# A change to a kernel

A Trainium2 kernel in raw Bass. Each change is traced through the code before it is run; then its result is given, and at the end why.

## The inputs

The reference program's inputs, by name, type and shape:

~~~text
L0_attn_x: float32 [4, 512, 512]
L0_attn_Wq: float32 [512, 512]
L0_attn_bq: float32 [512]
L0_attn_Wk: float32 [512, 512]
L0_attn_bk: float32 [512]
L0_attn_Wv: float32 [512, 512]
L0_attn_bv: float32 [512]
L0_attn_Wo: float32 [512, 512]
L0_attn_bo: float32 [512]
L0_ffn_gate_cp: float32 [8134]
L0_ffn_up_cp: float32 [8134]
L0_ffn_down_cp: float32 [8134]
~~~

## The kernel

This version passes the check below. Parts that the changes do not touch are left out, as marked.

~~~python
import math
from contextlib import ExitStack
import numpy as np
import concourse.bass as bass
from concourse import mybir
F32 = mybir.dt.float32
F32R = mybir.dt.float32r
F16 = mybir.dt.float16
BF16 = mybir.dt.bfloat16
U8 = mybir.dt.uint8
U32 = mybir.dt.uint32
ALU = mybir.AluOpType
ACT = mybir.ActivationFunctionType
AX_X = mybir.AxisListType.X
P = 128
B, S, D = 4, 512, 512
H, HD = 16, 32
INTER = 2048
KC = D // P
HPC = P // HD
QT = S // P
# ... lines 22 to 26 left out
ZR = P // 2
MOM = 20
# ... lines 29 to 34 left out
OFF = [0, 128, 384, 768]
PROBS = 1280
# ... lines 37 to 55 left out
def blend_shifted(at, step):
    out = np.zeros((4, 4, len(at)))
    for m in range(4):
        for d in range(m + 1):
            out[:, d] += CATMULL[:, m, None] * math.comb(m, d) * at ** (m - d) * step**d
# ... lines 61 to 70 left out
def weight_plan():
# ... lines 72 to 86 left out
    for g in range(NG):
        of, cols = 1 + g // 4, slice(g % 4 * P, (g % 4 + 1) * P)
        first = seg2[rows[g], 0]
        for p, (lo, hi) in enumerate(pieces(g)):
# ... lines 91 to 95 left out
            at = t2[rows[g], 0] + mid * delta - s
            poly = blend_shifted(at, SCALE * delta)
# ... lines 98 to 120 left out
def shape_constants():
# ... lines 122 to 137 left out
    key = np.arange(S)
    dist = np.broadcast_to((key - (S - 1)).astype(np.float32), (P, S)).copy()
    dist[(key[None, :] - (S - P)) > np.arange(P)[:, None]] = MASKED
# ... lines 141 to 144 left out
    zeros = np.zeros((P, 2 * B * (XT_ROWS - D) * S // P), np.float32)
    return {"c_basis": factor, "c_phase": np.concatenate([moments, pieces_of, zeros], axis=1),
            "c_mask": mask.reshape(P, -1).view(np.uint32), "c_dist": dist, "c_ident": np.eye(P, dtype=np.float32), "c_scale": scale.astype(np.float32)}
# ... lines 148 to 157 left out
def later(b):
    return not isinstance(b, int) or b > 0
# ... lines 160 to 163 left out
def build_kernel(nc, x, wq, wk, wv, wo, bq, bk, bv, bo, cpts, c_factor, c_bases, c_mask, c_dist, c_ident, c_scale,
# ... lines 165 to 169 left out
    xt_d = nc.dram_tensor("xt_scratch", (B * 2, XT_ROWS, S), F32, kind="Internal").ap()
    mom_d = nc.dram_tensor("moment_scratch", (B * 2, NG, MOM, S), F32, kind="Internal").ap()
# ... lines 172 to 174 left out
    with ExitStack() as outer:
        def sems(ctx, *names):
            return [ctx.enter_context(nc.semaphore(n)) for n in names]
        psum = [outer.enter_context(nc.psum_tensor(f"bank{i}", [P, 512], F32)) for i in range(8)]
# ... lines 179 to 181 left out
        chunk_room = lambda name, at: nc.alloc_sbuf_tensor_at(name, [P, 4, 512], F32, offset=w_at + at * KB)
        factor = {c: chunk_room(f"factor{c}", at) for c, at in ((0, 16), (1, 0), (2, 8), (3, 48))}
        taps = {c: chunk_room(f"taps{c}", at) for c, at in ((0, 48), (1, 32), (2, 40), (3, 56), (4, 24))}
        bm_early = nc.alloc_sbuf_tensor_at("bm_early", [P, len(BM_PAIRS), 2, P], F32R, offset=w_at + 16 * KB)
        xt_room = outer.enter_context(nc.sbuf_tensor("xt_room", [P, 2, KC, S], F32R))
        v_room = outer.enter_context(nc.sbuf_tensor("v_room", [P, QT, D], F32))
        mask = v_room[:].rearrange("p a n -> p (a n)").bitcast(U8).rearrange("p (g n) -> p g n", g=NG)
        res_st = sems(outer, *[f"res_st{t}" for t in range(QT)])
        xt_st, pad_st, bases_st, mask_ld, bme_ld, xt_ld = sems(outer, "xt_st", "pad_st", "bases_st", "mask_ld",
                                                               "bme_ld", "xt_ld")
        chunk_ld = sems(outer, *[f"chunk_ld{c}" for c in range(CHUNKS)])
        made = sems(outer, *[f"made{c}" for c in range(CHUNKS)])
        made_hi = sems(outer, *[f"made_hi{c}" for c in range(CHUNKS)])
        made_lo = sems(outer, *[f"made_lo{c}" for c in range(CHUNKS)])
        dup_ld = sems(outer, *[f"dup_ld{c}" for c in range(CHUNKS)])
        bd_ld = sems(outer, "bd_ld0", "bd_ld1")
        mom_sv = sems(outer, "mom_sv0", "mom_sv1")
        z_ld = sems(outer, *[f"z_ld{g}" for g in range(NG)])
        zm_ld = sems(outer, *[f"zm_ld{q}" for q in range(4)])
        stored = (res_st, xt_st)
        base = aligned(nc)
        room = lambda name, shape, dt, at: nc.alloc_sbuf_tensor_at(name, shape, dt, offset=base + int(at * KB))
# ... lines 204 to 206 left out
        z = room("z", [P, NG, S], F32R, 42)
        coef = room("coef", [P, 2, 512], F32R, 74.25)
        in_lo = [room("in_lo0", [P, S], F32R, 78.25), room("in_lo1", [P, S], F32R, 40)]
# ... lines 210 to 233 left out
        def load_windows(sp, t, g):
            b = BATCHES[t]
            for e in range(2):
                rows = bass.AP(xt_d.tensor, ((2 * b + e) * XT_ROWS + 8 * g) * S, [[S, WIN], [WIN_STEP * S, 4], [1, S]])
                at = e * ZR + MOM
                sp.dma_start(z[at:at + 4 * WIN, g, :].bitcast(F32), rows).then_inc(z_ld[g], 16)
# ... lines 240 to 286 left out
            sp.dma_start(pad, c_zero.rearrange("(a k) n -> a k n", a=2 * B)).then_inc(pad_st, 16)
        first, projected = attention(nc, outer, sems, psum, w_room, v_room, xt_room, stored, lay_out,
                  (wq, wk, wv, wo), bq, bk, bv, c_dist, c_ident, c_scale, x_t, xt_d, mid_d, base,
                  (load_basis, load_chunk, load_factor, load_taps, load_turned, load_mask, load_pieces, load_windows,
                   load_moments, copy_across),
                  (taps_op, taps_high, taps_low), bm_early, (bme_ld, pad_st, mom_sv), mom_d)
        then = ffn(nc, outer, sems, psum, w_room, v_room, xt_room, w_at, stored, mask, factor, taps, bm_early,
            (mask_ld, made, made_lo, dup_ld, bd_ld, mom_sv, z_ld, zm_ld, chunk_ld, xt_ld),
            (wgu_hi, wgu_lo, bd, z, coef, in_lo), base, (load_turned, load_pieces, load_windows, load_moments, copy_across),
            (taps_op, taps_high, taps_low), cpts, c_factor, moment_d, piece_d, xt_d, mom_d, mid_d, bo, out_t,
                   projected)
        block = outer.enter_context(nc.Block())
        @block.tensor
        def _(pe):
            first[0](pe)
            then[0](pe)
        @block.vector
        def _(dve):
            first[1](dve)
            then[1](dve)
        @block.scalar
        def _(act):
            first[2](act)
            then[2](act)
        @block.gpsimd
        def _(pool):
            first[3](pool)
            then[3](pool)
        @block.sync
        def _(sp):
            first[4](sp)
            then[4](sp)
HALF = H // 2
UNITS = {0: [("k", 1)], 1: [("q", 2)], 2: [("o", 0)], 3: [("k", 2)], 4: [("o", 1)], 5: [("o", 2)], 6: [("o", 3)],
         7: [("q", 3)], 8: [("k", 3)], 11: [("v", 0), ("q", 0)], 12: [("k", 0)], 13: [("v", 1), ("q", 1)],
         14: [("v", 2)], 15: [("v", 3)]}
TURNS = {2: [("c", 3)], 7: [("c", 0)], 9: [("x", 0), ("x", 1)], 10: [("x", 2), ("x", 3)], 11: [("c", 1)],
         15: [("c", 2)]}
SPLITS = {13: [(0, 0)], 14: [(0, 1)], 1: [(0, 2)], 2: [(0, 3)], 4: [(1, 0)], 5: [(1, 1)], 6: [(1, 2)], 7: [(1, 3)]}
FIRST_UNITS = {0: [("q", 1)], 1: [("k", 1)], 2: [("q", 2)], 3: [("k", 2)], 7: [("q", 3)]}
FIRST_SPLITS = {0: [(0, 2)], 1: [(0, 3)]}
def slope(h):
    return 2.0 ** (-8.0 / H * (h + 1))
def place(key, s):
    kind, n = key
    if s < HALF:
        return -1 if kind == "o" or key == ("c", 3) else 0
    return 1 if kind in "xv" or (kind in "qk" and n < 2) else 0
def units_at(b, s, carry):
    return FIRST_UNITS.get(s, []) if not later(b) and s < HALF else active(UNITS, s, carry)
def splits_at(b, s):
    return (SPLITS if later(b) or s > 2 else FIRST_SPLITS).get(s, [])
def steps_keys(steps, before=True):
    return [key for s in steps for key in UNITS.get(s, []) + TURNS.get(s, []) if before or place(key, s) == 0]
W_PIECES = 8
W_ROOMS = 7
STACK = 16 * ROLES
PJ_FIRST = [("x", t) for t in range(QT)] + [("q", 0), ("k", 0)] + [("v", t) for t in range(QT)] + [("q", 1)] + (
    steps_keys(range(HALF), before=False))
PJ_BODY = steps_keys([*range(HALF, H), *range(HALF)])
PJ_BODY_ENDS = list(PJ_BODY)
PJ_BODY_ENDS.remove(("o", 0))
PJ_BODY_ENDS.insert(PJ_BODY_ENDS.index(("c", 3)) + 1, ("o", 0))
MOMENTS = {12: 0, 13: 1, 14: 2}
PJ_LAST = [("k", 3), ("c", 1), ("m", 0), ("m", 1), ("m", 2), ("c", 2), ("o", 0), ("o", 1), ("c", 3), ("o", 2), ("o", 3)]
PJ_LAST_ENDS = [("k", 3), ("c", 1), ("m", 0), ("m", 1), ("m", 2), ("c", 2), ("c", 3)] + [("o", t) for t in range(QT)]
CARRIED = [("k", 3)] + [("c", c) for c in range(1, KC)] + [("o", t) for t in range(QT)] + [
    ("m", m) for m in range(3)]
def pj_before(key, b, body=PJ_BODY, at_end=PJ_LAST):
    if not later(b) and key in PJ_FIRST:
        return 0, PJ_FIRST.index(key)
    n = at_end.index(key) if key in CARRIED and b == B - 1 else body.index(key)
# ... lines 359 to 365 stand in the diff
def back(b, s, n):
    if s - n >= H:
        return None
    if s - n >= 0:
        return b, s - n
    return (b - 1, s - n + H) if later(b) else None
def active(table, s, carry):
    return [key for key in table.get(s, []) if carry or place(key, s) == 0]
def attention(nc, ctx, sems, psum, w_room, v_room, xt_room, stored, lay_out, weights, bq, bk, bv,
              c_dist, c_ident, c_scale, x_t, xt_d, mid_d, base, loads, blends, bm_early, early, mom_d):
    (load_basis, load_chunk, load_factor, load_taps, load_turned, load_mask, load_pieces, load_windows,
     load_moments, copy_across) = loads
    taps_op, taps_high, taps_low = blends
    bme_ld, pad_st, mom_sv = early
    sb = lambda n, s, dt: ctx.enter_context(nc.sbuf_tensor(n, s, dt))
    w_hi, w_lo = w_room[:, 0], w_room[:, 1]
    q_stack = sb("q_stack", [3 * HD, 2, HPC, S], F32R)
    k_stack = sb("k_stack", [3 * HD, 2, HPC, S], F32R)
    work = sb("work", [P, 3 * 2 * PROBS], F32)
    v_parts = sb("v_parts", [P, QT, H, VALUES], BF16)
    dist = sb("dist", [P, S], F32)
    bv_all = sb("bv_all", [P, D], F32)
    qk_full = sb("qk_full", [P, S], F32)
    assert aligned(nc) == base + 80 * 1024 + 256
    parts = sb("parts", [P, 4, S], F32R)
    ctx_sb = sb("ctx_sb", [P, 2, QT, P], F32)
    ctx_t = sb("ctx_t", [P, 2, KC, S], F32R)
    x_in = sb("x_in", [P, QT, D], F32)
    xt_hi, xt_lo = xt_room[:, 0], xt_room[:, 1]
    ident = sb("ident", [P, P], F32)
    ident16 = sb("ident16", [P, P], F16)
    b_qk = sb("b_qk", [P, 2, KC], F32)
    q_scale = sb("q_scale", [P, KC], F32)
    b_scaled = sb("b_scaled", [P, KC], F32)
    warm = sb("warm", [1, 1], F32)
    v_full = v_room
    ctx_tmp = sb("ctx_tmp", [P, 2, QT, HD], F32)
    stats = sb("stats", [P, QT, 6], F32)
    meanvar = sb("meanvar", [P, QT, 2], F32)
    varp = sb("varp", [P, QT], F32)
    rstd = sb("rstd", [P, QT], F32)
    shift = sb("shift", [P, QT], F32)
    minus_half = sb("minus_half", [P, QT], F32)
    neg_max = sb("neg_max", [P, 2, QT], F32)
    inv_sum = sb("inv_sum", [P, 2, QT], F32)
    probs = work[:, 0:2 * PROBS].rearrange("p (s n) -> p s n", s=2)
    probs16 = work[:, 2 * PROBS:4 * PROBS].bitcast(F16).rearrange("p (s e n) -> p s e n", s=2, e=2)
# ... lines 413 to 424 stand in the diff
    res_st, xt_st = stored
    (ident_ld, const_ld, dist_ld, wh_ready, wl_ready, wl_pool, small_set,
     pj_full, ln_stats, ln_mv, ln_var, rstd_ready, shift_ready, xn_ready, xh_ready,
     full_ready, ql_ready, v_rest, v_mid, vh_ready, v_done, s_full, t_done, p_ready, hi_ready,
     lo_ready, pt_full, av_full, av_read, ctx_ready, ch_ready) = sems(
        ctx, "ident_ld", "const_ld", "dist_ld", "wh_ready", "wl_ready", "wl_pool", "small_set", "pj_full", "ln_stats", "ln_mv",
        "ln_var", "rstd_ready", "shift_ready", "xn_ready", "xh_ready", "full_ready", "ql_ready", "v_rest", "v_mid",
        "vh_ready", "v_done", "s_full", "t_done", "p_ready", "p_hi_ready", "p_lo_ready",
        "pt_full", "av_full", "av_read", "ctx_ready", "ch_ready")
    mom_hi, = sems(ctx, "first_mom_hi")
    def w_piece(w, n):
        m, half = divmod(n, 2)
        return w[:, m, 2 * half:2 * half + 2, :]
    def attention_tensor(pe):
        def turn_x(b, t):
            bank, used = pj_use(("x", t), b)
            if later(b) or used:
                pe.wait_ge(pj_free[bank], used)
            pe.wait_ge(xn_ready, QT * b + t + 1)
            if not later(b) and t == 0:
                pe.wait_ge(ident_ld, 16)
            for c in range(KC):
                mm = pe.transpose(pj_bank[bank][:, c * P:(c + 1) * P], x_in[:, t, c * P:(c + 1) * P],
                                  ident[:])
            mm.then_inc(pj_full, 1)
        def product(bank, pairs, some):
            n = len(pairs)
            mm = None
            for k in some:
                l_hi, l_lo, r_hi, r_lo = pairs[k]
                pe.matmul(bank[:, :], l_hi, r_hi, start=(k == 0), stop=False)
                pe.matmul(bank[:, :], l_hi, r_lo, start=False, stop=False)
                mm = pe.matmul(bank[:, :], l_lo, r_hi, start=False, stop=(k == n - 1))
            if some[-1] == n - 1:
                mm.then_inc(pj_full, 1)
        def first_qk(name):
            bank, used = pj_use((name, 0), 0)
            m = "qk".index(name)
            pe.wait_ge(pj_free[bank], used)
            if m == 0:
                x_bank, x_used = pj_use(("x", QT - 1), 0)
                pe.wait_ge(pj_free[x_bank], x_used + 1)
            out = pj_bank[bank]
            for k in range(KC):
                if k % 2 == 0:
                    pe.wait_ge(wh_ready, 2 * m + k // 2 + 1)
                pe.matmul(out[:, :], w_hi[:, m, k, 0:P], xt_hi[:, k, :], start=(k == 0), stop=False)
                pe.matmul(out[:, :], w_hi[:, m, k, 0:P], xt_lo[:, k, :], start=False, stop=False)
            for k in range(KC):
                if k % 2 == 0:
                    pe.wait_ge(wl_ready, 2 * m + k // 2 + 1)
                mm = pe.matmul(out[:, :], w_lo[:, m, k, 0:P], xt_hi[:, k, :], start=False, stop=(k == KC - 1))
            mm.then_inc(pj_full, 1)
        def first_v():
            bank, used = pj_use(("v", 0), 0)
            pe.wait_ge(pj_free[bank], used)
            out = pj_bank[bank]
            for k in range(KC):
                if k % 2 == 0:
                    pe.wait_ge(wh_ready, 4 + k // 2 + 1)
                pe.matmul(out[:, :], xt_hi[:, k, 0:P], w_hi[:, 2, k, :], start=(k == 0), stop=False)
                pe.matmul(out[:, :], xt_lo[:, k, 0:P], w_hi[:, 2, k, :], start=False, stop=False)
            for k in range(KC):
                if k % 2 == 0:
                    pe.wait_ge(wl_ready, 4 + k // 2 + 1)
                mm = pe.matmul(out[:, :], xt_hi[:, k, 0:P], w_lo[:, 2, k, :], start=False, stop=(k == KC - 1))
            mm.then_inc(pj_full, 1)
        def project_qk(b, name, c, some=(0, 1, 2, 3)):
            bank, used = pj_use((name, c), b)
            m = "qk".index(name)
            if some[0] == 0:
                pe.wait_ge(pj_free[bank], used)
                if c == 0 and m == 0:
                    x_bank, x_used = pj_use(("x", QT - 1), b)
                    pe.wait_ge(pj_free[x_bank], x_used + 1)
            cols = slice(c * P, (c + 1) * P)
            product(pj_bank[bank], [(w_hi[:, m, k, cols], w_lo[:, m, k, cols], xt_hi[:, k, :],
                                     xt_lo[:, k, :]) for k in range(KC)], some)
        def project_v(b, t, some=(0, 1, 2, 3)):
            bank, used = pj_use(("v", t), b)
            if some[0] == 0:
                pe.wait_ge(pj_free[bank], used)
                x_bank, x_used = pj_use(("x", t), b)
                pe.wait_ge(pj_free[x_bank], x_used + 1)
            rows = slice(t * P, (t + 1) * P)
            product(pj_bank[bank], [(xt_hi[:, k, rows], xt_lo[:, k, rows], w_hi[:, 2, k, :],
                                     w_lo[:, 2, k, :]) for k in range(KC)], some)
        def scores(b, s, i):
            c, h = divmod(s, HPC)
            if not later(b) and s == 0 and i == 0:
                pe.wait_ge(head_ld, 2 * STACK)
# ... lines 516 to 526 stand in the diff
                if not later(b) and s == 0:
                    pe.wait_ge(small_set, 3)
                pe.wait_ge(hi_ready, H * b + s + 1)
                pe.wait_ge(lo_ready, H * b + s + 1)
            if later(b) or 2 * s + i // 2 > 0:
                pe.wait_ge(pt_free[i % 2], 2 * (H * b + s) + i // 2)
            n = i + 1
            for part in range(2):
                for k in range(n):
                    mm = pe.transpose(pt_bank[i % 2][:, (part * n + k) * P:(part * n + k + 1) * P],
                                      probs16[:, s % 2, part, OFF[i] + k * P:OFF[i] + (k + 1) * P],
                                      ident16[:])
            mm.then_inc(pt_full, 1)
        def weigh_values(b, s, i):
            if i == 0:
                if later(b) or s >= 1:
                    pe.wait_ge(av_read, H * b + s)
                if s % HALF == 0:
                    pe.wait_ge(v_done, 2 * QT * b + QT * (s // HALF + 1))
            bank = av_bank
            pe.wait_ge(pt_free[i % 2], 2 * (H * b + s) + i // 2 + 1)
            n = i + 1
            for k in range(n):
                at = 2 * OFF[i] + k * P
                pe.matmul(bank[:, i * VALUES:(i + 1) * VALUES], probs_t[:, s % 2, at:at + P],
                          v_parts[:, k, s, :], start=(k == 0), stop=False)
                at += n * P
                mm = pe.matmul(bank[:, i * VALUES:i * VALUES + 2 + 2 * HD], probs_t[:, s % 2, at:at + P],
                               v_parts[:, k, s, 0:2 + 2 * HD], start=False, stop=(k == n - 1))
            if i == QT - 1:
                mm.then_inc(av_full, 1)
        def turn_ctx(b, c):
            bank, used = pj_use(("c", c), b)
            pe.wait_ge(pj_free[bank], used)
            pe.wait_ge(ctx_ready, H * b + HPC * (c + 1))
            for q in range(QT):
                mm = pe.transpose(pj_bank[bank][:, q * P:(q + 1) * P], ctx_sb[:, c % 2, q, :], ident[:])
            mm.then_inc(pj_full, 1)
        def project_out(b, q, some=(0, 1, 2, 3)):
            bank, used = pj_use(("o", q), b)
            if q == 0:
                c_bank, c_used = pj_use(("c", max(some) if len(some) < KC else KC - 1), b)
            if some[0] == 0:
                pe.wait_ge(pj_free[bank], used)
            if q == 0:
                pe.wait_ge(pj_free[c_bank], c_used + 1)
            if some[0] == 0:
                if q == 0:
                    if not later(b):
                        pe.wait_ge(wl_pool, 2)
            rows = slice(q * P, (q + 1) * P)
            product(pj_bank[bank], [(ctx_t[:, 0, c, rows], ctx_t[:, 1, c, rows],
                                     w_hi[:, 3, c, :], w_lo[:, 3, c, :]) for c in range(KC)], some)
        def moment(m):
            bank, used = pj_use(("m", m), B - 1)
            pe.wait_ge(pj_free[bank], used)
            if m == 0:
                pe.wait_ge(bme_ld, 16)
            some = [(n, c) for n, (of, c) in enumerate(BM_PAIRS) if of == m]
            for n, c in some:
                first, last = n == some[0][0], n == some[-1][0]
                pe.matmul(pj_bank[bank][:, :], bm_early[:, n, 0, :], xt_hi[:, c, :], start=first, stop=False)
                pe.matmul(pj_bank[bank][:, :], bm_early[:, n, 0, :], xt_lo[:, c, :], start=False, stop=False)
                mm = pe.matmul(pj_bank[bank][:, :], bm_early[:, n, 1, :], xt_hi[:, c, :], start=False, stop=last)
            mm.then_inc(pj_full, 1)
        def unit(b, s, key, some=(0, 1, 2, 3)):
            of, (kind, n) = b + place(key, s), key
            if kind in "qk":
                project_qk(of, kind, n, some)
            elif kind == "v":
                project_v(of, n, some)
            else:
                project_out(of, n, some)
        def step(b, s, carry):
            own, turned, weighed = back(b, s, 0), back(b, s, 2), back(b, s, 3)
            units, turns = units_at(b, s, carry), active(TURNS, s, carry)
            early, rest = ([], units) if s == 3 else (units[:1], units[1:])
            for i in range(2):
                if own:
                    scores(b, s, i)
            for i in range(2):
                if weighed:
                    weigh_values(*weighed, i)
            for key in early:
                unit(b, s, key, (0, 1))
            if s == 9:
                for key in turns:
                    turn_x(b + place(key, s), key[1])
            for i in range(2, QT):
                if own:
                    scores(b, s, i)
            if turned:
                turn_probs(*turned, 0)
            for key in early:
                unit(b, s, key, (2,))
            if turned:
                turn_probs(*turned, 1)
            for i in range(2, QT):
                if weighed:
                    weigh_values(*weighed, i)
            for key in early if s != 2 or not later(b) else []:
                unit(b, s, key, (3,))
            for i in range(2, QT):
                if turned:
                    turn_probs(*turned, i)
            if s == 3 and carry:
                project_out(b - 1, 0, (3,))
            for key in rest:
                unit(b, s, key)
            for key in turns if s != 9 else []:
                (turn_x if key[0] == "x" else turn_ctx)(b + place(key, s), key[1])
        for t in range(QT):
            turn_x(0, t)
        first_qk("q")
        first_qk("k")
        first_v()
        for t in range(1, QT):
            project_v(0, t)
        for s in range(HALF):
            step(0, s, False)
        for b in range(1, B):
            for s in range(HALF, H):
                step(b - 1, s, True)
            for s in range(HALF):
                step(b, s, True)
        for s in range(HALF, H + 3):
            step(B - 1, s, False)
            if s in MOMENTS:
                moment(MOMENTS[s])
            if s > H:
                project_out(B - 1, s - H - 1, (0, 1, 2))
        turn_ctx(B - 1, KC - 1)
        for q in range(2):
            project_out(B - 1, q, (3,))
        for q in range(2, QT):
            project_out(B - 1, q)
    def attention_vector(dve):
        def tile_stats(b, t):
            dve.wait_ge(x_ld[t], 16 * b + 16)
            dve.bn_stats(stats[:, t, :], x_in[:, t, :]).then_inc(ln_stats, 1)
        def norm_stats(b, tiles):
            for t in tiles:
                tile_stats(b, t)
            pair_stats(b, tiles)
        def pair_stats(b, tiles):
            dve.wait_ge(ln_stats, QT * b + tiles[-1] + 1)
            dve.nop(nofuse=True)
            for t in tiles:
                dve.bn_aggr(meanvar[:, t, :], stats[:, t, :]).then_inc(ln_mv, 1)
            dve.wait_ge(ln_mv, QT * b + tiles[-1] + 1)
            two = slice(tiles[0], tiles[-1] + 1)
            dve.tensor_scalar(varp[:, two], meanvar[:, two, 1], EPS, None, ALU.add).then_inc(ln_var, 1)
        def norm_apply(b, t):
            if t % 2 == 0:
                dve.wait_ge(rstd_ready, 2 * b + t // 2 + 1)
            dve.tensor_scalar(x_in[:, t, :], x_in[:, t, :], meanvar[:, t, 0:1], rstd[:, t:t + 1],
                              ALU.subtract, ALU.mult).then_inc(xn_ready, 1)
        def norm_shift(b, n):
            two = slice(2 * n, 2 * n + 2)
            dve.wait_ge(rstd_ready, 2 * b + n + 1)
            dve.scalar_tensor_tensor(shift[:, two], meanvar[:, two, 0], -1.0, rstd[:, two], ALU.mult, ALU.mult
                                     ).then_inc(shift_ready, 1)
        def x_low(b, t):
            bank, _ = pj_use(("x", t), b)
            rows = slice(t * P, (t + 1) * P)
            dve.wait_ge(xh_ready, QT * b + t + 1)
            if later(b) and t == 0:
                dve.wait_ge(xt_st, 32 * b)
            dve.tensor_tensor(xt_lo[:, :, rows], pj_bank[bank][:, :].rearrange("p (c n) -> p c n", c=KC),
                              xt_hi[:, :, rows].bitcast(F32), ALU.subtract).then_inc(pj_free[bank], 1)
        def v_take(b, t):
            bank, _ = pj_use(("v", t), b)
            dve.wait_ge(pj_full, pj_total(("v", t), b))
            if later(b) and t == 0:
                dve.wait_ge(v_done, 2 * QT * b)
            dve.tensor_tensor(v_full[:, t, :], pj_bank[bank][:, :], bv_all[:], ALU.add
                              ).then_inc(pj_free[bank], 1)
        def v_split(b, half, t):
            heads = slice(half * HALF, (half + 1) * HALF)
            full = v_full[:, t, :].rearrange("p (h d) -> p h d", h=H)[:, heads]
            n = 2 * QT * b + QT * half + t + 1
            dve.wait_ge(vh_ready, n)
            first, second, third = (v_parts[:, t, heads, 2 + part * HD:2 + (part + 1) * HD] for part in range(3))
            dve.tensor_tensor(full, full, first, ALU.subtract).then_inc(v_rest, 1)
            dve.wait_ge(v_rest, n)
            dve.tensor_copy(second, full).then_inc(v_mid, 1)
            dve.wait_ge(v_mid, n)
            dve.tensor_tensor(third, full, second, ALU.subtract).then_inc(v_done, 1)
        def bias_and_max(b, s, tiles):
            if (later(b) or s >= 2) and tiles[0] == 0:
                dve.wait_ge(lo_ready, H * b + s - 1)
            for i in tiles:
                n = (i + 1) * P
# ... lines 720 to 726 stand in the diff
            dve.wait_ge(pt_full, 4 * (H * b + s) + i + 1)
            if i == 0 and (later(b) or s >= 2):
                dve.wait_ge(av_full, H * b + s - 1)
            dve.tensor_copy(probs_t[:, s % 2, 2 * OFF[i]:2 * OFF[i] + n],
                            pt_bank[i % 2][:, 0:n]).then_inc(pt_free[i % 2], 1)
        def normalize(b, s):
            c, h = divmod(s, HPC)
            dve.wait_ge(av_full, H * b + s + 1)
            if later(b) or s >= 2:
                dve.wait_ge(ctx_ready, H * b + s - 1)
            heads = av_bank[:, 0:QT * VALUES].rearrange("p (q n) -> p q n", q=QT)
            dve.reciprocal(inv_sum[:, s % 2, :], heads[:, :, 0])
            dve.tensor_reduce(ctx_tmp[:, s % 2],
                              heads[:, :, 2:].rearrange("p q (t d) -> p q d t", t=3),
                              AX_X, ALU.add).then_inc(av_read, 1)
            dve.wait_ge(av_read, H * b + s + 1)
            if h == 0 and (later(b) or c >= 2):
                dve.wait_ge(pj_full, pj_total(("c", (c - 2) % KC), b if c >= 2 else b - 1))
            dve.tensor_tensor(ctx_sb[:, c % 2, :, h * HD:(h + 1) * HD], ctx_tmp[:, s % 2],
                              inv_sum[:, s % 2, :].unsqueeze(2).broadcast_to([P, QT, HD]),
                              ALU.mult).then_inc(ctx_ready, 1)
        def ctx_low(b, c):
            bank, _ = pj_use(("c", c), b)
            dve.wait_ge(ch_ready, KC * b + c + 1)
            dve.tensor_tensor(ctx_t[:, 1, c, :], pj_bank[bank][:, :], ctx_t[:, 0, c, :].bitcast(F32),
                              ALU.subtract).then_inc(pj_free[bank], 1)
        def add_residual(b, q):
            bank, _ = pj_use(("o", q), b)
            dve.wait_ge(pj_full, pj_total(("o", q), b))
            dve.wait_ge(res_ld[q], 16 * b + 16)
            dve.tensor_tensor(x_in[:, q, :], pj_bank[bank][:, :], x_in[:, q, :], ALU.add
                              ).then_inc(pj_free[bank], 1)
        def step(b, s, carry, carried):
            turned, weighed = back(b, s, 2), back(b, s, 3)
            last = (s - 1) % H
            before = b - 1 if s == 0 else b
            if s > H or (s == 0 and not later(b)):
                units = turns = []
            else:
                units = [(before + place(key, last), key) for key in active(UNITS, last, carried)]
                turns = [(before + place(key, last), key) for key in active(TURNS, last, carried)]
            if s < H:
                bias_and_max(b, s, (0, 1))
            for of, (kind, n) in units:
                if kind == "v" and n > 0:
                    v_take(of, n)
                elif kind == "o" and n > 0:
                    add_residual(of, n)
            if s == 11:
                for of, (_, n) in turns:
                    x_low(of, n)
            if s < H:
                bias_and_max(b, s, (2, 3))
            if carry and s in (8, 9):
                norm_shift(b + 1, s - 8)
            if not later(b) and s == 0:
                v_split(b, 0, 0)
                v_split(b, 0, 1)
            if s == 3:
                for of, (_, c) in turns:
# ... lines 787 to 810 left out
        def moment_low(m):
            bank, _ = pj_use(("m", m), B - 1)
            dve.wait_ge(mom_hi, m + 1)
            at = 2 * (m % 2)
            dve.tensor_tensor(parts[:, at + 1, :], pj_bank[bank][:, :], parts[:, at, :].bitcast(F32), ALU.subtract
                              ).then_inc(pj_free[bank], 1)
# ... lines 817 to 820 left out
        def first_low(m):
            bank, used = pj_use(("qk"[m], 0), 0)
            dve.wait_ge(pj_free[bank], used + 1)
# ... lines 824 to 889 left out
    def attention_scalar(act):
        def x_high(b, t):
            bank, _ = pj_use(("x", t), b)
            act.wait_ge(pj_full, pj_total(("x", t), b))
            if later(b) and t == 0:
                act.wait_ge(xt_st, 32 * b)
            act.copy(xt_hi[:, :, t * P:(t + 1) * P],
                     pj_bank[bank][:, :].rearrange("p (c n) -> p c n", c=KC)).then_inc(xh_ready, 1)
# ... lines 898 to 902 left out
        def qk_high(b, name, c):
# ... lines 904 to 908 left out
            if later(b) or c > 0 or m > 0:
                act.wait_ge(ql_ready, 8 * b + 2 * c + m)
            act.activation(qk_full[:], pj_bank[bank][:, :], ACT.Identity, bias=bias,
                           scale=scale).then_inc(full_ready, 1)
            if c > 0:
                if not later(b) and c == 1:
                    act.wait_ge(head_ld, 2 * STACK)
                act.wait_ge(stacked[m][(c - 1) % 2], 2 * STACK * b + STACK * ((c - 1) // 2 + 1))
            elif later(b):
                act.wait_ge(stacked[m][1], 2 * STACK * b)
            act.activation(parts[:, 2 * m, :], pj_bank[bank][:, :], ACT.Identity, bias=bias,
                           scale=scale).then_inc(pj_free[bank], 1)
        def v_high(b, half, t):
            heads = slice(half * HALF, (half + 1) * HALF)
            if half == 0:
                bank, used = pj_use(("v", t), b)
                act.wait_ge(pj_free[bank], used + 1)
            if (later(b) or half) and t == 0:
                if later(b):
# ... lines 928 to 930 left out
        def exponentials(b, s):
            for i in range(QT):
                act.wait_ge(t_done, 64 * b + 4 * s + i + 1)
                tile = probs[:, s % 2, OFF[i]:OFF[i] + (i + 1) * P]
# ... lines 935 to 937 left out
        def probs_high(b, s):
            act.wait_ge(p_ready, H * b + s + 1)
            if later(b) or s >= 2:
                act.wait_ge(pt_full, 4 * (H * b + s - 1))
            act.copy(probs16[:, s % 2, 0, :], probs[:, s % 2, :]).then_inc(hi_ready, 1)
        def take_turned(b, s, i):
            n = 2 * (i + 1) * P
            act.wait_ge(pt_full, 4 * (H * b + s) + i + 1)
            if later(b) or s >= 2:
                act.wait_ge(av_full, H * b + s - 1)
            act.copy(probs_t[:, s % 2, 2 * OFF[i]:2 * OFF[i] + n],
                     pt_bank[i % 2][:, 0:n]).then_inc(pt_free[i % 2], 1)
        def ctx_high(b, c):
            bank, _ = pj_use(("c", c), b)
            act.wait_ge(pj_full, pj_total(("c", c), b))
            act.copy(ctx_t[:, 0, c, :], pj_bank[bank][:, :]).then_inc(ch_ready, 1)
# ... lines 954 to 973 left out
        def moment_high(m):
# ... lines 975 to 980 left out
            act.copy(parts[:, 2 * (m % 2), :], pj_bank[bank][:, :]).then_inc(mom_hi, 1)
# ... lines 982 to 1008 left out
        for s in range(HALF, H + 3):
# ... lines 1010 to 1012 left out
            if s == H:
                act.wait_ge(t_done, 4 * H * B)
# ... lines 1015 to 1022 left out
    def attention_gpsimd(pool):
# ... lines 1024 to 1028 left out
        def qk_low(b, name, c):
            m = "qk".index(name)
            bank, used = pj_use((name, c), b)
            pool.wait_ge(pj_free[bank], used + 1)
            pool.tensor_tensor(parts[:, 2 * m + 1, :], qk_full[:], parts[:, 2 * m, :].bitcast(F32),
                               ALU.subtract).then_inc(ql_ready, 1)
        def probs_low(b, s):
            pool.wait_ge(hi_ready, H * b + s + 1)
            pool.tensor_tensor(probs16[:, s % 2, 1, :], probs[:, s % 2, :], probs16[:, s % 2, 0, :],
                               ALU.subtract).then_inc(lo_ready, 1)
        def step(b, s, carry, carried):
# ... lines 1040 to 1044 left out
            if s < H and (s or later(b)):
# ... lines 1046 to 1065 left out
    def attention_sync(sp):
        def load_x(b, t):
            sp.dma_start(x_in[:, t, :], rows_of(x_t, QT * b + t)).then_inc(x_ld[t], 16)
        def store_xt(b):
            bank, used = pj_use(("x", QT - 1), b)
            sp.wait_ge(pj_free[bank], used + 1)
# ... lines 1072 to 1075 left out
        def stack(b, c, some=(0, 1)):
            if later(b) or c >= 2:
                sp.wait_ge(s_full, 64 * b + 16 * (c - 1))
                sp.nop(nofuse=True)
            for m, stacks in ((0, q_stack), (1, k_stack))[some[0]:some[-1] + 1]:
# ... lines 1081 to 1093 left out
        def store_sum(b, q):
            bank, used = pj_use(("o", q), b)
            sp.wait_ge(pj_free[bank], used + 1)
            sp.nop(nofuse=True)
            sp.dma_start(rows_of(mid_d, QT * b + q), x_in[:, q, :]).then_inc(res_st[q], 16)
        def first_head(m):
            sp.wait_ge(ql_ready, m + 1)
            sp.nop(nofuse=True)
            for role, low in enumerate(((0, 1, 0), (0, 0, 1))[m]):
                sp.dma_start((q_stack, k_stack)[m][role * HD:(role + 1) * HD, 1, 0].bitcast(F32),
# ... lines 1104 to 1120 left out
        sp.dma_start(dist[:], c_dist).then_inc(dist_ld, 16)
# ... lines 1122 to 1137 left out
            for q in range(QT):
                sp.wait_ge(pj_full, pj_total(("x", q), b))
                sp.nop(nofuse=True)
                load_residual(b - 1, q)
            store_xt(b)
            stack(b, 0)
            if b == 1:
                lay_out(sp, 1)
            stack(b, 1)
            if b == 1:
                lay_out(sp, 2)
            if b == B - 1:
                sp.wait_ge(pj_full, pj_total(("v", QT - 1), b))
                load_chunk(sp, 0)
            store_sum(b - 1, 0)
            stack(b, 2)
            if b == 1:
                lay_out(sp, 3)
            store_sum(b - 1, 1)
            store_sum(b - 1, 2)
            room_for_x(b, 0)
            room_for_x(b, 1)
            store_sum(b - 1, 3)
            room_for_x(b, 2)
            room_for_x(b, 3)
        stack(B - 1, 3)
        sp.wait_ge(pj_full, pj_total(("k", KC - 1), B - 1))
        load_basis(sp)
        load_chunk(sp, 1)
        load_chunk(sp, 2)
        for q in range(QT):
            load_residual(B - 1, q)
        sp.wait_ge(v_done, 2 * QT * B)
        load_mask(sp)
        for m in range(3):
            bank, used = pj_use(("m", m), B - 1)
            sp.wait_ge(pj_free[bank], used + 1)
            per = 8 if m < 2 else 4
            for e in range(2):
                sp.dma_start(mom_d[2 * (B - 1) + e, :, 8 * m:8 * m + per, :],
                             parts[0:NG * per, 2 * (m % 2) + e, :].bitcast(F32)).then_inc(mom_sv[m % 2], 16)
        sp.wait_ge(lo_ready, H * B)
        load_pieces(sp, 0)
        sp.wait_ge(pt_full, QT * H * B)
        sp.wait_ge(xt_st, 32 * B)
        sp.wait_ge(pad_st, 16)
        for g in range(4):
            load_windows(sp, 0, g)
        sp.wait_ge(mom_sv[0], 64)
        sp.wait_ge(mom_sv[1], 32)
        load_moments(sp, 0, 0)
        load_pieces(sp, 1)
        load_turned(sp, 1)
        load_factor(sp, 3)
        sp.wait_ge(av_full, H * B)
        for g in range(4, 8):
            load_windows(sp, 0, g)
        load_moments(sp, 0, 1)
        for q in range(QT - 1):
            store_sum(B - 1, q)
        sp.wait_ge(pj_full, pj_total(("o", QT - 1), B - 1))
# ... lines 1199 to 1209 stand in the diff
MOM_STEPS = (8, 9)
GEN_FRONT = {k: k + 2 for k in range(MOM_STEPS[0] + 1)}
GEN_BACK = {k: k + 1 for k in range(MOM_STEPS[1] + 1, NG - 1)}
def ffn_order():
    order = [("gen", 0, 0, 1), ("gen", 1, 0, 1)]
    turn = 0
    for k in range(STEPS):
        t, g = divmod(k, NG)
        order.append(("gu", k, 0, turn % 2))
        if t:
            turn += 1
        if k in GEN_FRONT:
            order.append(("gen", GEN_FRONT[k], 0, 1))
        if k >= LAG:
            order.append(("down", k - LAG, 0, None))
        if k in GEN_BACK:
            order.append(("gen", GEN_BACK[k], 0, 1))
        if t == 0 and g in MOM_STEPS:
            order.append(("mom", 1, MOM_STEPS.index(g), 1))
        elif 0 < t < B - 1 and g in (6, 8):
            order.append(("mom", t + 1, g // 2 - 3, turn % 2))
            turn += 1
    return order + [("down", k, 0, None) for k in range(STEPS - LAG, STEPS)]
TAPS = {1: [(2, 7)], 2: [(3, 0), (3, 1)], 3: [(3, 2), (3, 3)], 4: [(3, 4), (3, 5), (3, 6)], 5: [(3, 7), (4, 0)],
        6: [(4, 1), (4, 2)], 7: [(4, 3), (4, 4)], 8: [(4, 5), (4, 6)], 9: [(4, 7)]}
HIGHS = {0: 2, 4: 3, 8: 4}
ORDER = ffn_order()
MOM_TILES = ((0, 1), (2,))
def used_before(at):
    pair = ORDER[at][3]
    return next((item for item in ORDER[at - 1::-1] if item[3] == pair), None) if at else None
def pair_of(kind, n, half=0):
    return next(p for what, m, h, p in ORDER if (what, m, h) == (kind, n, half))
def ffn(nc, ctx, sems, psum, w_room, v_room, xt_room, w_at, stored, mask, factor, taps, bm_early, early, rooms, base,
        loads, blends, cpts, c_factor, moment_d, piece_d, xt_d, mom_d, mid_d, bo, out_t, projected):
    mask_ld, made, made_lo, dup_ld, bd_ld, mom_sv, z_ld, zm_ld, chunk_ld, xt_ld = early
    wgu_hi, wgu_lo, bd, z, coef, in_lo = rooms
    turned_of, first_pieces, windows_of, moments_of, copy_across = loads
    taps_op, taps_high, taps_low = blends
    KB = 1024
    def room(name, shape, dt, at):
        return nc.alloc_sbuf_tensor_at(name, shape, dt, offset=base + int(at * KB))
    bo_all = room("bo_all", [P, D], F32, 74.25)
    bm = room("bm", [P, len(BM_PAIRS), 2, P], F32R, 80.25)
    silu = room("silu", [P, 2, S], F32, 87.25)
    inner = room("inner", [P, 2, S], F32, 91.25)
    in_hi = room("in_hi", [P, 2, S], F32R, 95.25)
    w_new = room("w_new", [P, 2, 512], F32, 99.25)
    resid = room("resid", [P, QT, D], F32, 103.25)
    mom_st = room("mom_st", [P, 2, 2, S], F32R, 111.25)
    factor[4] = room("factor4", [P, 4, 512], F32, 103.25)
    wd_hi = w_room[:, 0].rearrange("p a c n -> p (a c) n")
    wd_lo = w_room[:, 1].rearrange("p a c n -> p (a c) n")
    pairs = (psum[0:2], psum[2:4])
    sum_bank = psum[4:8]
    res_st, xt_st = stored
    mid_ld = sems(ctx, *[f"mid_ld{q}" for q in range(QT)])
    out_st = sems(ctx, *[f"out_st{q}" for q in range(QT)])
    (bm_ld, bo_ld, bo_added, mom_full, mom_hi, mom_lo, gen_full, start_read, w_merged, wh_ready, wl_ready,
     gate_full, up_full, silu_ready, inner_ready, ih_ready, il_ready, down_done, tile_full, sum_ready) = sems(
        ctx, "f_bm_ld", "f_bo_ld", "f_bo_added", "f_mom_full", "f_mom_hi", "f_mom_lo", "f_gen_full", "f_start_read",
# ... lines 1271 to 1278 left out
    def ffn_tensor(pe):
# ... lines 1280 to 1282 left out
        def room_for(at):
            before = used_before(at)
# ... lines 1285 to 1343 left out
        for at, (kind, n, half, p) in enumerate(ORDER):
# ... lines 1345 to 1351 left out
            room_for(at)
# ... lines 1353 to 1418 left out
    def ffn_vector(dve):
# ... lines 1420 to 1453 left out
        for kind, n, half, _ in ORDER[2:]:
            if kind == "gu":
# ... lines 1456 to 1460 left out
                for at, (c, i) in enumerate(TAPS.get(n, [])):
# ... lines 1462 to 1466 left out
                    if at == 0 and n in GEN_FRONT:
# ... lines 1468 to 1584 left out
def kernel(**inputs):
# ... lines 1586 to 1599 left out
    result = nc.dram_tensor("result", (B, S, D), F32, kind="ExternalOutput").ap()
# ... lines 1601 to 1603 left out
~~~

## The check

Each version is built for the chip and then run in the instruction-level simulator with its race detector on. The run must end, and the outputs must be finite and agree with the reference within bounds. A version can fail by a data race, a semaphore race, a deadlock, NaN or inf, wrong values, a read of memory that it has not written, or a refusal by the build. The simulator fills memory that was never written with NaN and refuses most reads of bytes that still belong to an earlier tile. The race detector takes semaphore waits and drains, with what follows from them, as order. Queue order serves between TensorE's matmuls and transposes, except in the row-tile case below; on another engine it does not order a compute instruction's write after an earlier compute instruction's read, whatever the distance. It also counts as data races, when nothing orders them, two engines on one PSUM bank and 32-partition quadrant, reads included; two matmuls from different row tiles of one tiling mode into one bank and quadrant; and two Pool instructions in which different Q7 cores both read or both write the same 16 partitions, the cores being counted from each operand's start partition. A wait on an engine's compute instruction covers its earlier compute instructions. Most reads of SBUF or PSUM bytes last written under another tensor's name are refused, padding included.

## Change 1, to the kernel above

~~~diff
--- before.py
+++ after.py
@@ -359,7 +359,7 @@
     return (b if key in CARRIED else b - 1), len(PJ_FIRST) + n
 def pj_use(key, b):
     times, rest = pj_before(key, b)
-    return rest % 3, times * (len(PJ_BODY) // 3) + rest // 3
+    return rest % 2, times * (len(PJ_BODY) // 2) + rest // 2
 def pj_total(key, b):
     times, rest = pj_before(key, b, PJ_BODY_ENDS, PJ_LAST_ENDS)
     return times * len(PJ_BODY) + rest + 1
@@ -413,12 +413,12 @@
     probs_t = work[:, 4 * PROBS:6 * PROBS].bitcast(F16).rearrange("p (s n) -> p s n", s=2)
     at = W_ROOMS * 2 * D
     w_raw = work[:, 0:at].rearrange("p (s c n) -> p s c n", s=W_ROOMS, c=2)
-    pj_bank, score_bank, av_bank = [psum[0], psum[1], psum[6]], psum[2:4], psum[7]
+    pj_bank, score_bank, av_bank = psum[0:2], [psum[2], psum[3], psum[6]], psum[7]
     pt_bank = [p[:, :].bitcast(F16) for p in psum[4:6]]
     x_ld = sems(ctx, *[f"x_ld{t}" for t in range(QT)])
     w_ld = sems(ctx, *[f"w_ld{n}" for n in range(W_ROOMS)])
     head_ld, = sems(ctx, "first_head_ld")
-    pj_free = sems(ctx, "pj_free0", "pj_free1", "pj_free2")
+    pj_free = sems(ctx, "pj_free0", "pj_free1")
     pt_free = sems(ctx, "pt_free0", "pt_free1")
     stacked = [sems(ctx, f"{m}_stacked0", f"{m}_stacked1") for m in "qk"]
     res_ld = sems(ctx, *[f"res_ld{t}" for t in range(QT)])
@@ -516,11 +516,12 @@
             elif i == 0 and (h == 0 or (not later(b) and s == 1)):
                 pe.wait_ge(stacked[0][c % 2], 2 * STACK * b + STACK * (c // 2 + 1))
                 pe.wait_ge(stacked[1][c % 2], 2 * STACK * b + STACK * (c // 2 + 1))
-            if later(b) or 4 * s + i >= 2:
-                pe.wait_ge(t_done, 64 * b + 4 * s + i - 1)
+            use = 64 * b + 4 * s + i
+            if use >= 3:
+                pe.wait_ge(t_done, use - 2)
             n = max(2, i + 1) * P
             at = 1 if not later(b) and s == 0 else c % 2
-            pe.matmul(score_bank[i % 2][:, 0:n], q_stack[:, at, h, i * P:(i + 1) * P],
+            pe.matmul(score_bank[use % 3][:, 0:n], q_stack[:, at, h, i * P:(i + 1) * P],
                       k_stack[:, at, h, 0:n], start=True, stop=True).then_inc(s_full, 1)
         def turn_probs(b, s, i):
             if i == 0:
@@ -720,7 +721,7 @@
                 dve.wait_ge(s_full, 64 * b + 4 * s + i + 1)
                 dve.nop(nofuse=True)
                 dve.tensor_tensor_reduce(
-                    probs[:, s % 2, OFF[i]:OFF[i] + n], score_bank[i % 2][:, 0:n], dist[:, S - n:S],
+                    probs[:, s % 2, OFF[i]:OFF[i] + n], score_bank[(64 * b + 4 * s + i) % 3][:, 0:n], dist[:, S - n:S],
                     -slope(s), 3.4e38, ALU.add, ALU.min, neg_max[:, s % 2, i:i + 1]).then_inc(t_done, 1)
         def take_turned(b, s, i):
             n = 2 * (i + 1) * P
@@ -1199,11 +1200,12 @@
         load_taps(sp, 3)
         load_taps(sp, 4)
         store_sum(B - 1, QT - 1)
-    ended = [0, 0, 0]
+    ended = [0, 0]
     for q in range(QT):
         bank, used = pj_use(("o", q), B - 1)
         ended[bank] = max(ended[bank], used + 1)
-    return (attention_tensor, attention_vector, attention_scalar, attention_gpsimd, attention_sync), (pj_free, ended)
+    return (attention_tensor, attention_vector, attention_scalar, attention_gpsimd, attention_sync), (
+        pj_free + [t_done], ended + [4 * H * B])
 BATCHES = [B - 1, *range(B - 1)]
 STEPS = B * NG
 LAG = 2
~~~

### Trace

1. The diff, hunk by hunk.
 - `pj_use`: the projection ring goes from three banks to two. Bank is `rest % 2`, and the prior use count is `times * (len(PJ_BODY) // 2) + rest // 2`.
 - Bank map: `pj_bank` becomes psum[0:2], `score_bank` becomes psum 2, 3, 6, and `av_bank` stays psum[7].
 - Semaphores: `pj_free2` goes away.
 - `scores`: `use = 64*b + 4*s + i`, bank `use % 3`, wait `t_done >= use - 2` from use 3 on.
 - `bias_and_max`: reads the score bank with the same index.
 - Tail: `ended` has two entries, and the tuple handed to the FFN gains `t_done` with `4 * H * B`.

2. Does the ring divide evenly? UNITS holds 16 keys (k1, q2, o0, k2, o1, o2, o3, q3, k3, v0, q0, k0, v1, q1, v2, v3) and TURNS holds 8, so `PJ_BODY` has 24 and 24 // 2 = 12. `PJ_FIRST` is x0..x3, q0, k0, v0..v3, q1 (11) plus those of steps 0..7 with place 0: k1, q2, k2, q3, c0. That makes 16. Both lengths are even, so the bank parity runs on across the seams. First trips: x0 is bank 0 used 0, x1 is bank 1 used 0, x2 is bank 0 used 1, which waits `pj_free[0] >= 1`. The numbering is consistent.

3. Score banks. Use 0, 1, 2 take banks 2, 3, 6 with no wait. Use 3 goes back to psum[2] and waits `t_done >= 1`, the release of use 0. A middle trip, b=1 s=0 i=0: use 64, bank 64 % 3 = 1, wait 62; the bank's previous use is 61, whose `t_done` is number 62. The last, use 255: bank 0, wait 253, previous use 252. The DVE read uses `(64 * b + 4 * s + i) % 3`, the same expression, behind `s_full >= 64*b+4*s+i+1`. Each wait covers exactly the preceding reader, and the matmul has `start=True`, so old bits do no harm. psum[6] has no other attention user after the new map. This part closes.

4. Handover. `t_done` ends at 64 * 4 = 256, and `4 * H * B` is 256. The FFN lines that consume `projected` are left out; the value itself is reachable.

5. Now the units that stay open while others are issued. In `step`, a split unit normally runs (0,1), (2,), (3,) with only scores, transposes of probs and values in between, none of which takes a projection bank. The exception in the body is o0 at s=2: with `later(b)` its part 3 is held until `if s == 3 and carry: project_out(b - 1, 0, (3,))`, and c3 is turned at the end of step 2. Does c3 share o0's bank? In the body o0 is index 16 and c3 index 17, so rest is 32 and 33: banks 0 and 1. c3 needs index 15 (q2) released, not o0. It does not block on o0.
 After that, k2 (index 18, rest 34, bank 0) needs o0 released before step 3 ends on PE. Where the vector engine calls `add_residual(of, 0)` stands in left-out lines, so that place stays undecided.

6. The x turns: x2 (body 3) needs x0 (body 2-ring predecessor 1) released, and v0 (5) needs x2 (3). `x_low` for x2 and x3 runs at DVE step 11 after `bias_and_max(b, s, (0, 1))`. PE has issued scores 0 and 1 of step 11 before its early v0, so this wait can be met.

7. The last batch has a different order, `PJ_LAST`: k3 0, c1 1, m0 2, m1 3, m2 4, c2 5, o0 6, o1 7, c3 8, o2 9, o3 10. For b = 3 these keys are in `CARRIED`, so times = 3 and rest = 16 + n:
 - o0: rest 22, bank 0, used 36 + 11 = 47.
 - o1: rest 23, bank 1, used 47.
 - c3: rest 24, bank 0, used 36 + 12 = 48.
 So c3 is the next user of o0's bank.

8. PE order at the end: at s = 17, `if s > H: project_out(B - 1, s - H - 1, (0, 1, 2))` issues o0 parts 0..2; at s = 18 the same for o1. Then `turn_ctx(B - 1, KC - 1)`, and only after it `for q in range(2): project_out(B - 1, q, (3,))`.
 `turn_ctx` begins with `pe.wait_ge(pj_free[bank], used)`, here `pj_free[0] >= 48`. Before o0 the bank has 47 uses, one release each, so number 48 must be o0's.

9. Can o0 be released earlier? Its release is in `add_residual`, after `dve.wait_ge(pj_full, pj_total(("o", q), b))`. `product` increments `pj_full` only `if some[-1] == n - 1`, that is with part 3. In `PJ_LAST_ENDS` o0 stands after c3, so the total it waits for includes c3's own increment too. Part 3 of o0 sits behind the blocked `turn_ctx` in the PE stream. A blocked PE wait holds all later matmuls; the queue's pull-ahead concerns weight loads alone (the Trainium skill, TensorE page), and the MATMULs stay in program order.
 Cycle: c3 waits for o0's release, that waits for `pj_full` from o0 part 3 and from c3, and these wait for c3's bank. With three banks o0, o1 and c3 had rest 22, 23, 24 in three different banks, which is what the tail order needed.

10. Could another increment satisfy count 48? Bank 0's later uses are c3 and o2 (rest 25 is bank 1, rest 26 for o3 is bank 0), so correcting that: o2 is bank 1 and o3 bank 0. Both come after c3 on PE. None helps.

11. Weighing. The score ring is sound, with each reuse closed by `pe.wait_ge(t_done, use - 2)`. The two-bank ring cannot hold o0 and o1 open while c3 is turned. The stall is on every schedule, at PE's `turn_ctx(3, 3)`, and a stall at k2 in the body would be of the same kind. No unordered access was found before it. The forecast is a deadlock.

Verdict before the run: it deadlocks (chance of passing: 2 in 100).

### Result

The version deadlocked.

~~~text
DeadlockException: Deadlock detected!
simulate(): machine quiescent with 10 timeline(s) still parked — deadlock:
  Core 0: DVE waits for ACT, ACT waits for PE, PE waits for DVE.
  Core 0: DVE is stuck at I-8563 (TensorTensor, kernel.py:752): ch_ready (Sem213) is 15 and must be >= 16. ACT I-10257 (TensorCopy, kernel.py:954) would add 1, but ACT is stuck at it.
  Core 0: ACT is stuck at I-10257 (TensorCopy, kernel.py:954): pj_full (Sem190) is 94 and must be >= 95. PE I-4947 (Matmult, kernel.py:564) would add 1, but comes 4 instructions after I-4943, where PE is stuck; 4 more instructions would add to it.
  Core 0: PE is stuck at I-4943 (EventSemaphore, just before kernel.py:564): pj_free0 (Sem171) is 47 and must be >= 48. DVE I-8563 (TensorTensor, kernel.py:752) would add 1, but DVE is stuck at it; 2 more instructions would add to it.
  Core 0: PL is stuck at I-10996 (EventSemaphore, just before kernel.py:1485): f_ih_ready (Sem238) is 0 and must be >= 1. ACT I-10282 (TensorCopy, kernel.py:1400) would add 1, but comes 16 instructions after I-10257, where ACT is stuck; 63 more instructions would add to it.
  Core 0: SP is stuck at I-11567 (EventSemaphore, just before 
~~~

## Trying a fix

Steps 7 to 9 found this fault: PE stands before `turn_ctx(3, 3)` at `pj_free0` 47 of 48, so ACT's `pj_full` stays 94 of 95 and DVE's `ch_ready` 15 of 16. Only o0 may stay open, with c3 next in `PJ_LAST`; the printed message is cut at SP.

~~~diff
--- before.py
+++ after.py
@@ -349,5 +349,5 @@
 PJ_BODY_ENDS.insert(PJ_BODY_ENDS.index(("c", 3)) + 1, ("o", 0))
 MOMENTS = {12: 0, 13: 1, 14: 2}
-PJ_LAST = [("k", 3), ("c", 1), ("m", 0), ("m", 1), ("m", 2), ("c", 2), ("o", 0), ("o", 1), ("c", 3), ("o", 2), ("o", 3)]
+PJ_LAST = [("k", 3), ("c", 1), ("m", 0), ("m", 1), ("m", 2), ("c", 2), ("o", 0), ("c", 3), ("o", 1), ("o", 2), ("o", 3)]
 PJ_LAST_ENDS = [("k", 3), ("c", 1), ("m", 0), ("m", 1), ("m", 2), ("c", 2), ("c", 3)] + [("o", t) for t in range(QT)]
 CARRIED = [("k", 3)] + [("c", c) for c in range(1, KC)] + [("o", t) for t in range(QT)] + [
@@ -655,10 +655,9 @@
             if s in MOMENTS:
                 moment(MOMENTS[s])
-            if s > H:
-                project_out(B - 1, s - H - 1, (0, 1, 2))
+            if s == H + 1:
+                project_out(B - 1, 0, (0, 1, 2))
         turn_ctx(B - 1, KC - 1)
-        for q in range(2):
-            project_out(B - 1, q, (3,))
-        for q in range(2, QT):
+        project_out(B - 1, 0, (3,))
+        for q in range(1, QT):
             project_out(B - 1, q)
     def attention_vector(dve):
~~~

o0 keeps rest 22 on bank 0 and c3 gets rest 23 on bank 1, free once c2 is released. o1, rest 24, then waits for o0, whose part 3 stands before it. `PJ_LAST_ENDS` still matches the order of completion, and `ended` becomes 50 and 49. The remaining risk is the handover of psum[6], whose FFN lines are left out, and a race there may have been hidden. A pass is likely. Chance of passing: 82 in 100.

The patched version passed the check.

The run confirms that the tail no longer locks, and it reported no race at the FFN's handover. The lines that consume `projected` are left out, so the text cannot show which wait orders psum[6] there. The patched version was not run on a chip. The patch cures the fault. It gives up o1's early parts 0 to 2 at s = 18; the two-bank ring and the three score banks stay. The reorder and the new issue order were tested only together.

## Why change 1 failed

The rule comes from the code: a bank may not be claimed again ahead of the instructions that let its holder release it. Before the change the third bank of the ring protected these lines: o0, o1 and c3 fell on three banks, and c3 waited for c2.

The waits are the kernel's own, so a chip would hang too (not run).

The trace in hindsight. The real cause was reached; steps 7 to 9 decided it.

One false phrase, in step 10: "Bank 0's later uses are c3 and o2". o2 has rest 25, bank 1; the later uses are c3 and o3, as the same step then corrects.

Step 5 left open where o0 is released in the body, because those lines are left out. The run reached the last batch's c3, so k2 did not stall. Step 6 is also silent on the releases of x0 and x1, which stand in left-out lines; the run passed them. Step 9 names the residual's wait on DVE; the message parks DVE at c3's `ch_ready`, a wait the step did not name. Step 4 left the handover's consumer unread, and the patched version passed with it.

To carry over. When a ring of banks loses a slot, list every use that is held open while later uses are issued, the last batch's separate order included, and check that no use maps to the holder's bank if it is issued ahead of an instruction that the holder's release needs, such as the holder's final part.
